# A change to a kernel

A Trainium2 kernel in Tile for eight cores. Each change is traced through the code before it is run; then its result is given, and at the end why.

## The reference

~~~python
import numpy as np
import jax
import jax.numpy as jnp
def _softmax(x, axis=-1):
    return jax.nn.softmax(x, axis=axis)
def _gelu(x):
    return jax.nn.gelu(x, approximate=True)
def _silu(x):
    return jax.nn.silu(x)
def _sigmoid(x):
    return jax.nn.sigmoid(x)
def _layernorm(x, axis=-1, eps=1e-05):
    m = jnp.mean(x, axis=axis, keepdims=True)
    v = jnp.var(x, axis=axis, keepdims=True)
    return (x - m) / jnp.sqrt(v + eps)
def _scatter_add(tgt, idx, src, axis=0):
    return tgt.at[idx].add(src)
def _segment_sum(src, seg, n):
    return jax.ops.segment_sum(src, seg, n)
kernel_name = 'mk_adj_resnorm_d1_adj_r2_84101d'
def setup_float32(seed: int=0):
    np.random.seed(seed)
    _w = jnp.asarray
    def _rec_inputs():
        import jax
        import jax.numpy as jnp
        _gk = jax.random.key(0)
        x = -0.0005207 + 1.001 * jax.random.normal(jax.random.fold_in(_gk, 1), (4096, 128), jnp.float32)
        _a = jax.random.bernoulli(jax.random.fold_in(_gk, 2), 0.00195312, (4096, 4096))
        _a = jnp.logical_or(_a, jnp.swapaxes(_a, -1, -2))
        _a = jnp.logical_or(_a, jnp.eye(4096, dtype=bool))
        _af = _a.astype(jnp.float32)
        _af = _af * jax.random.uniform(jax.random.fold_in(_gk, 3), (4096, 4096), jnp.float32, 0.05, 5.41998)
        adj = _af
        return (x, adj)
    x, adj = _rec_inputs()
    def _L0_gnn_setup():
        import jax, jax.numpy as jnp
        import numpy as np
        N = 4096
        C = 128
        key = jax.random.key(0)
        k1, k2, k3 = jax.random.split(key, 3)
        x = jax.random.normal(k1, (N, C), dtype=jnp.float32)
        evals = jax.random.uniform(k2, (N,), dtype=jnp.float32)
        evecs = jax.random.normal(k3, (N, N), dtype=jnp.float32)
        t = jnp.ones((1,), dtype=jnp.float32)
        return {'x': x, 'evals': evals, 'evecs': evecs, 't': t}
    _L0_gnn_all = _L0_gnn_setup()
    _L0_gnn_in = {k: v for k, v in _L0_gnn_all.items() if k in ('evals', 't')}
    del _L0_gnn_all
    return {'x': x, 'adj': adj, 'L0_gnn_evals': _L0_gnn_in['evals'], 'L0_gnn_t': _L0_gnn_in['t']}
def reference_float32(x, adj, L0_gnn_evals, L0_gnn_t):
    import jax
    import jax.numpy as jnp
    def _L0_gnn_ref(x, evals, evecs, t):
        import jax, jax.numpy as jnp
        import numpy as np
        N = 4096
        C = 128
        t_eff = jnp.clip(t[0], 1e-08, None)
        x_spec = jnp.einsum('nk,nc->kc', evecs, x)
        coefs = jnp.exp(-evals * t_eff)[:, None]
        out = jnp.einsum('nk,kc->nc', evecs, coefs * x_spec)
        return out
    x = _layernorm(x + _L0_gnn_ref(x, L0_gnn_evals, adj, L0_gnn_t), axis=-1)
    return x
_drawn_inputs = setup_float32
def setup_float32(seed=0):
    import zlib
    import numpy as np
    out = dict(_drawn_inputs(seed))
    spreads = {}
    factors = {}
    for name, (base, spread) in spreads.items():
        noise = np.random.default_rng([zlib.crc32(name.encode()), seed]).standard_normal(out[name].shape)
        drawn = base * np.exp(spread * noise) if base else spread * noise
        out[name] = jnp.asarray(drawn.astype(out[name].dtype))
    for name, factor in factors.items():
        out[name] = (out[name] * factor).astype(out[name].dtype)
    return out
def setup_inputs():
    return {k: jnp.asarray(v).astype(jnp.bfloat16) for k, v in setup_float32(0).items()}
def reference(**inputs):
    out = reference_float32(**{k: v.astype(jnp.float32) for k, v in inputs.items()})
    return jax.tree.map(lambda v: v.astype(jnp.bfloat16), out)
~~~

## The kernel

This version passes the check below.

~~~python
from concourse import mybir, bass
from concourse import masks
from concourse.libnrt import PhysicalAddress, get_dma_mask_from_physical, logical_to_physical_core_id
FP32 = mybir.dt.float32
BF16 = mybir.dt.bfloat16
ACT = mybir.ActivationFunctionType
ALU = mybir.AluOpType
ET = mybir.EngineType
def input_shard_spec():
    return {
        "x": (("core_a", "core_b"), None),
        "adj": (("core_a", "core_b"), "hbm"),
        "L0_gnn_evals": ("hbm",),
    }
def peer(arm, rank):
    lg = arm.logical - arm.logical % 8 + rank
    phys = logical_to_physical_core_id(lg, arm.node_id_4, trn_type="TRN2")
    return PhysicalAddress.from_phys(phys), get_dma_mask_from_physical(arm.pa.phys, phys)
def engines_of(mask, lo, n):
    found = [e for e in range(16) if mask >> e & 1][lo:lo + n]
    assert len(found) == n
    return sum(1 << e for e in found)
def kernel(tc, ins, outs):
    nc = tc.nc
    x, adj, ev, t = ins["x"], ins["adj"], ins["L0_gnn_evals"], ins["L0_gnn_t"]
    out = outs[0]
    PSUM = bass.MemoryType.PSUM
    K = [512, 512, 512, 512]
    BASE = [0, 512, 1024, 1536]
    NT = [k // 128 for k in K]
    NG = len(K)
    with (
        tc.tile_pool(name="big", bufs=1) as big,
        tc.tile_pool(name="stream", bufs=16) as stream,
        tc.tile_pool(name="ps_x", bufs=1, space=PSUM) as ps_x,
        tc.tile_pool(name="ps_y", bufs=1, space=PSUM) as ps_y,
        tc.tile_pool(name="ps_o", bufs=1, space=PSUM) as ps_o,
    ):
        av = adj.rearrange("(p i w) k -> p w i k", i=2, w=4)
        tb = big.tile([8, 1], BF16, name="tb")
        evs = big.tile([8, 256], BF16, name="evs")
        x_sb = big.tile([128, 2, 4, 128], BF16, name="x_sb")
        nc.scalar.dma_start(out=evs[:], in_=ev.rearrange("(g k) -> g k", g=8))
        nc.scalar.dma_start(out=tb[:], in_=t[:].unsqueeze(0).broadcast_to([8, 1]))
        def load(g, jx):
            k, nw = K[g], 512 // K[g]
            at = stream.tile([128, nw, 2, k], BF16, name="a")
            if nw == 1:
                for i in range(2):
                    nc.sync.dma_start(out=at[:, 0, i], in_=av[:, jx, i, BASE[g]:BASE[g] + k])
            else:
              for w in range(nw):
                nc.sync.dma_start(out=at[:, w], in_=av[:, jx * nw + w, :, BASE[g]:BASE[g] + k])
            return at
        ident = big.tile([128, 128], BF16, name="ident")
        masks.make_identity(nc, ident[:])
        sel = big.tile([128, 4, 32], BF16, name="sel")
        nc.gpsimd.memset(sel[:], 0.0)
        for q in range(4):
            nc.gpsimd.affine_select(out=sel[:], in_=sel[:], compare_op=ALU.not_equal, fill=1.0,
                                    base=-32 * q, pattern=[[0, 4], [-1, 32]], channel_multiplier=1)
        center = big.tile([128, 128], BF16, name="center")
        nc.gpsimd.tensor_scalar(out=center[:], in0=ident[:], scalar1=-1.0 / 128, scalar2=None, op0=ALU.add)
        halves = big.tile([128, 32], BF16, name="halves")
        nc.gpsimd.tensor_scalar(out=halves[:], in0=sel[:, 0, :], scalar1=0.5, scalar2=None, op0=ALU.mult)
        identf = big.tile([8, 8], FP32, name="identf")
        nc.gpsimd.tensor_copy(identf[:], ident[0:8, 0:8])
        mine = [big.tile([128, NT[g], 128], BF16, name=f"mine{g}") for g in range(NG)]
        two = [0, 1, 2, 3]
        got = [big.tile([128, 4 if g in two else 3, K[g] // 4 if g in two else K[g]], BF16, name=f"got{g}") for g in range(NG)]
        half = [big.tile([128, 2, K[g] // 4 if g in two else K[g]], BF16, name=f"half{g}") for g in range(NG)]
        own_y = {g: big.tile([128, 128], BF16, name=f"own_y{g}") for g in two}
        both = [big.tile([128, NT[g], 128], BF16, name=f"both{g}") for g in range(NG)]
        yrep = [[[big.tile([128, NT[g] // 2, 2, 128], BF16, name=f"yrep{g}_{b}_{h}") for h in range(2)] for b in range(2)] for g in range(NG)]
        T = [big.tile([128, K[g] // 64, 4, 32, 2], FP32, name=f"T{g}") for g in range(NG)]
        part = [big.tile([128, 2, 2, 2, 64], BF16, name=f"part{h}") for h in range(3)]
        recv = [big.tile([128, 2, 2, 128], BF16, name=f"recv{h}") for h in range(3)]
        every = [big.tile([128, 8, 256], BF16, name=f"every{h}") for h in range(2)]
        res = [big.tile([128, 256], BF16, name=f"res{h}") for h in range(2)]
        coef = big.tile([128, 2, 8], FP32, name="coef")
        xs_ps = [None] * NG
        y_ps = {}
        with (
            tc.manual_schedule(engines={ET.PE, ET.DVE, ET.Activation, ET.Pool, ET.SP}),
            tc.collective(replica_groups=[list(range(8))], sems=15,
                          shared_outs=[*(both[g][:] for g in two), *(r[:] for r in got), *(r[:] for r in recv),
                                       *(e[:] for e in every)]) as cc,
        ):
            RS, AG = cc.sems[0:4], dict(zip(two, cc.sems[4:8]))
            PAIR, GATHER, LOCAL, LAST = cc.sems[8:11], cc.sems[11:13], cc.sems[13], cc.sems[14]
            zero = big.tile([128, 512], BF16, name="zero")
            nc.vector.memset(zero[:], 0.0)
            eps = big.tile([128, 1], FP32, name="eps")
            nc.vector.memset(eps[:], 1e-5)
            A = [ps_o.tile([128, 256], FP32, name=f"o{a}") for a in range(4)]
            B = []
            def warm(n, start=True):
                for _ in range(n):
                    nc.tensor.matmul(A[0][:], lhsT=zero[:, 0:128], rhs=zero[:, 0:256], start=start, stop=start, skip_group_check=True)
            a_sb = {}
            nc.sync.dma_start(out=x_sb[:].rearrange("p i w c -> p (i w c)"), in_=x.rearrange("(p n) c -> p (n c)", p=128))
            for g in range(NG):
                for jx in range(K[g] // 128):
                    a_sb[g, jx] = load(g, jx)
            def s1(g, jx):
                a = a_sb[g, jx]
                nw = 512 // K[g]
                hn = NT[g] // 2
                if jx == 0:
                    xs_ps[g] = [ps_x.tile([128, NT[g] // 2, 128], FP32, name=n) for n in ("xsA", "xsB")]
                for w in range(nw):
                    for i in range(2):
                        for tau in range(NT[g]):
                            k0 = tau // 2 * 256 + tau % 2
                            nc.tensor.matmul(xs_ps[g][tau // hn][:, tau % hn, :], lhsT=a[:, w, i, k0:k0 + 255:2], rhs=x_sb[:, i, jx * nw + w, :],
                                             start=(jx == 0 and w == 0 and i == 0 and tau % hn == 0),
                                             stop=(jx == 4 // nw - 1 and w == nw - 1 and i == 1), skip_group_check=True)
            def turn(g, jx):
                a, nw = a_sb[g, jx], 512 // K[g]
                for w in range(nw):
                    src = a[:, w].rearrange("p i k -> p (i k)").bitcast(FP32).rearrange("p (i q u) -> p i q u", i=2, u=32)
                    nc.vector.transpose(T[g][:, :, jx * nw + w, :, :].rearrange("p q m i -> p i q m"), src)
            def scale_a(g):
                hn, b = NT[g] // 2, BASE[g] // 256
                for tau in range(hn):
                    nc.scalar.activation(out=mine[g][:, tau, :], in_=xs_ps[g][0][:, tau, :], func=ACT.Copy,
                                         scale=coef[:, tau % 2, b:b + 1])
            def scale_d(g):
                hn, b = NT[g] // 2, BASE[g] // 256
                if hn == 2:
                    cf = coef[:, :, b + 1:b + 2].broadcast_to([128, 2, 128])
                    nc.vector.tensor_tensor(out=mine[g][:, 2:4, :], in0=xs_ps[g][1][:], in1=cf, op=ALU.mult)
                else:
                    nc.vector.tensor_scalar(out=mine[g][:, 1, :], in0=xs_ps[g][1][:, 0, :], scalar1=coef[:, 1, b:b + 1], scalar2=None, op0=ALU.mult)
            def fused(make, sem, local, with_self=True):
                for arm in tc.SwitchCoreId([ET.Pool], n=256):
                    me = arm.logical % 8
                    own = me >> 1
                    cross = peer(arm, me ^ 4)[1]
                    sends = []
                    for d in range(4):
                        if d == 0 and not with_self:
                            continue
                        pa, mask = peer(arm, me ^ 2 * d)
                        lo, n = ((4, 4), (0, 4) if with_self else (0, 8), (0, 4), (4, 4))[d]
                        engines = engines_of(mask & ~cross if d < 2 else cross, lo, n)
                        src, dst = make(own, d)
                        sends.append(bass.RemoteDMATransfer(
                            dma_engine_mask=engines, srcs=[src],
                            dsts=[bass.Dst(dst, rid=pa.rid, pnc=pa.pnc, write_sem=sem.sem)]))
                    cc.remote_dma_fused(sends, local_sem=local)
            def scatter(g):
                fused(lambda own, d: (mine[g][:, own ^ d, :], got[g][:, own, :]), RS[g], LOCAL)
                cc.wait_inc(RS[g], 16, acquire=[got[g][:]])
            def add_own(g):
                nc.vector.tensor_add(half[g][:], got[g][:, 0:2, :], got[g][:, 2:4, :])
                nc.vector.tensor_add(own_y[g][:], half[g][:, 0, :], half[g][:, 1, :])
            def allgather(g):
                fused(lambda own, d: (own_y[g][:], both[g][:, own, :]), AG[g], LOCAL)
                cc.wait_inc(AG[g], 16, acquire=[both[g][:]])
            def direct(g):
                fused(lambda own, d: (mine[g][:].rearrange("p e c -> p (e c)"), got[g][:, d - 1, :]), RS[g], LOCAL, with_self=False)
                cc.wait_inc(RS[g], 16, acquire=[got[g][:]])
            def add_all(g):
                nc.vector.tensor_add(half[g][:, 0, :], mine[g][:].rearrange("p e c -> p (e c)"), got[g][:, 0, :])
                nc.vector.tensor_add(half[g][:, 1, :], got[g][:, 1, :], got[g][:, 2, :])
                nc.vector.tensor_add(both[g][:].rearrange("p e c -> p (e c)"), half[g][:, 0, :], half[g][:, 1, :])
            def spread(g, b, late=False):
                n = NT[g] * 128
                for h in range(2):
                    if late:
                        y_ps[g, b, h] = ps_x.tile([128, n], FP32, name=("xsA", "xsB")[h])
                    else:
                        y_ps[g, b, h] = ps_y.tile([128, n], FP32, name=("yA", "yB")[h])
                    rows = slice(64 * b + 32 * h, 64 * b + 32 * h + 32)
                    nc.tensor.matmul(y_ps[g, b, h][:], lhsT=sel[rows].rearrange("p a i -> p (a i)"),
                                     rhs=both[g][rows, :, :].rearrange("p e c -> p (e c)"),
                                     start=True, stop=True, tile_position=(64 * b + 32 * h, 0), skip_group_check=True)
            def evac(g, b, h, copy):
                copy(yrep[g][b][h][:].rearrange("p q e c -> p (q e c)"), y_ps[g, b, h][:])
            def s2(g, b, cols, start=False, stop=False):
                dst = [B[a][:] for a in range(4)] if cols is HI else [A[a][:, cols] for a in range(4)]
                order = [(h, hq, e) for h in range(2) for hq in range(NT[g] // 2) for e in range(2)]
                for h, hq, e in order:
                    for a in range(4):
                        rows = slice(32 * a, 32 * a + 32)
                        m = T[g][rows, 4 * hq + 2 * b + h, :, :, :].rearrange("p w m i -> p (w m i)").bitcast(BF16)
                        nc.tensor.matmul(dst[a], lhsT=yrep[g][b][h][rows, hq, e, :], rhs=m[:, 2 * cols.start + e:2 * cols.stop:2],
                                         start=(start and (h, hq, e) == order[0]), stop=(stop and (h, hq, e) == order[-1]),
                                         tile_position=(32 * a, 0), skip_group_check=True)
            ALL, LO, HI = slice(0, 256), slice(0, 128), slice(128, 256)
            def pair(k, banks, lo):
                for a in range(4):
                    dst = part[k][:, a // 2, :, a % 2, :]
                    src = banks[a][:, lo:lo + 128].rearrange("p (w n) -> p w n", w=2)
                    if a % 2 == 0:
                        nc.vector.tensor_copy(dst, src)
                    else:
                        nc.scalar.copy(dst, src)
                for arm in tc.SwitchCoreId([ET.Pool], n=256):
                    me = arm.logical % 8
                    b = me & 1
                    sends = []
                    used = 0
                    for d in (1, 0):
                        pa, mask = peer(arm, me ^ d)
                        engines = engines_of(mask & ~used, 0, 8)
                        used |= engines
                        sends.append(bass.RemoteDMATransfer(
                            dma_engine_mask=engines, srcs=[part[k][:, b ^ d].rearrange("p w a n -> p (w a n)")],
                            dsts=[bass.Dst(recv[k][:, b].rearrange("p w n -> p (w n)"), rid=pa.rid, pnc=pa.pnc, write_sem=PAIR[k].sem)]))
                    cc.remote_dma_fused(sends, local_sem=LOCAL)
                cc.wait_inc(PAIR[k], 16, acquire=[recv[k][:]])
            def add_x():
                for w in range(4):
                    for i in range(2):
                        for a in range(4):
                            rows = slice(32 * a, 32 * a + 32)
                            nc.tensor.matmul(A[a][:, 64 * w + i:64 * w + 64:2], lhsT=x_sb[rows, i, w, :], rhs=halves[rows, :],
                                             start=(w == 0 and i == 0), stop=False, tile_position=(32 * a, 0), skip_group_check=True)
            acc = [None] * 4
            def total(w, tile):
                acc[w] = tile
                got_parts = [recv[k][:, q, w % 2, :] for k in ([0] if w < 2 else range(1, len(recv))) for q in range(2)]
                for i, p in enumerate(got_parts):
                    nc.tensor.matmul(tile, lhsT=p, rhs=center[:], start=(i == 0), stop=(i == len(got_parts) - 1))
            roots = {}
            def norm(h):
                sq = big.tile([128, 128], BF16, name=f"sq{h}")
                st = big.tile([128, 6], FP32, name=f"st{h}")
                ss = big.tile([128, 3], FP32, name=f"ss{h}")
                rs = big.tile([128, 2], FP32, name=f"rs{h}")
                nc.vector.bn_stats(st[:], acc[2 * h])
                nc.vector.bn_aggr(ss[:, 0:2], st[:])
                nc.scalar.activation(out=sq[:], in_=acc[2 * h + 1], func=ACT.Square, scale=128 ** -0.5, accum_out=ss[:, 2:3])
                roots[h] = rs
                nc.scalar.activation(out=rs[:], in_=ss[:, 1:3], func=ACT.Sqrt, bias=eps[:])
            def finish(h):
                rs = roots[h]
                nc.vector.reciprocal(rs[:], rs[:])
                nc.vector.tensor_scalar(out=res[h][:, 0:128], in0=acc[2 * h], scalar1=rs[:, 0:1], scalar2=None, op0=ALU.mult)
                nc.scalar.activation(out=res[h][:, 128:256], in_=acc[2 * h + 1], func=ACT.Copy, scale=rs[:, 1:2])
            ov = out.rearrange("(r m j) c -> m r (j c)", r=8, m=128)
            def gather(h):
                for arm in tc.SwitchCoreId([ET.Pool, ET.SP], n=256):
                    me = arm.logical % 8
                    if me == 0:
                        nc.sync.dma_start(out=ov[:, 0, 256 * h:256 * h + 256], in_=res[h][:])
                        cc.wait_inc(GATHER[h], 3 * 16 + 4 * 8, acquire=[every[h][:]])
                        nc.sync.dma_start(out=ov[:, 1:8, 256 * h:256 * h + 256], in_=every[h][:, 1:8, :])
                    else:
                        pa, mask = peer(arm, 0)
                        n = 16 if me < 4 else 8
                        cc.remote_dma(every[h][:, me, :], res[h][:], remote_sem=GATHER[h], pid=pa.pnc,
                                      routing_id=pa.rid, dma_engine_mask=engines_of(mask, 0, n), local_sem=LAST)
                        if h == 1:
                            cc.wait_inc(LAST, 2 * n, acquire_for_writing=[r[:] for r in res], block_collective=True)
            tf = big.tile([8, 1], FP32, name="tf")
            et = big.tile([8, 256], FP32, name="et")
            ex = big.tile([8, 256], FP32, name="ex")
            cps = ps_y.tile([128, 2, 8], FP32, name="yB")
            dummy = big.tile([8, 256], FP32, name="dummy")
            warm(15)
            nc.vector.tensor_scalar(out=tf[:], in0=tb[:], scalar1=1e-8, scalar2=None, op0=ALU.max)
            nc.vector.tensor_scalar(out=et[:], in0=evs[:], scalar1=tf[:], scalar2=None, op0=ALU.mult)
            nc.scalar.activation(out=ex[:], in_=et[:], func=ACT.Exp, scale=-1.0)
            s1(0, 0)
            for e in range(2):
                nc.tensor.matmul(cps[:, e, :], lhsT=ex[:, e::2], rhs=identf[:], start=True, stop=True)
            nc.scalar.copy(coef[:], cps[:])
            turn(0, 0)
            s1(0, 1)
            add_x()
            turn(0, 1)
            s1(0, 2)
            turn(0, 2)
            s1(0, 3)
            turn(0, 3)
            warm(4, False)
            scale_a(0)
            nc.scalar.activation(out=dummy[:], in_=ex[:], func=ACT.Sqrt)
            scale_d(0)
            turn(1, 0)
            s1(1, 0)
            turn(1, 1)
            s1(1, 1)
            turn(1, 2)
            s1(1, 2)
            scatter(0)
            turn(1, 3)
            s1(1, 3)
            warm(4, False)
            scale_d(1)
            scale_a(1)
            add_own(0)
            s1(2, 0)
            turn(2, 0)
            s1(2, 1)
            turn(2, 1)
            s1(2, 2)
            turn(2, 2)
            scatter(1)
            allgather(0)
            s1(2, 3)
            turn(2, 3)
            warm(1, False)
            scale_d(2)
            scale_a(2)
            spread(0, 0)
            add_own(1)
            s1(3, 0)
            evac(0, 0, 0, nc.scalar.copy)
            turn(3, 0)
            evac(0, 0, 1, nc.scalar.copy)
            s1(3, 1)
            turn(3, 1)
            spread(0, 1)
            scatter(2)
            turn(3, 2)
            allgather(1)
            s1(3, 2)
            evac(0, 1, 0, nc.scalar.copy)
            evac(0, 1, 1, nc.vector.tensor_copy)
            s1(3, 3)
            add_own(2)
            spread(1, 0)
            scale_a(3)
            scale_d(3)
            s2(0, 0, ALL)
            turn(3, 3)
            evac(1, 0, 0, nc.scalar.copy)
            allgather(2)
            scatter(3)
            evac(1, 0, 1, nc.scalar.copy)
            spread(1, 1, True)
            s2(0, 1, ALL)
            evac(1, 1, 0, nc.scalar.copy)
            evac(1, 1, 1, nc.vector.tensor_copy)
            add_own(3)
            spread(2, 0)
            spread(2, 1, True)
            s2(1, 0, ALL)
            evac(2, 0, 0, nc.scalar.copy)
            evac(2, 0, 1, nc.vector.tensor_copy)
            allgather(3)
            evac(2, 1, 0, nc.scalar.copy)
            evac(2, 1, 1, nc.vector.tensor_copy)
            s2(2, 0, ALL)
            s2(2, 1, ALL)
            spread(3, 0)
            spread(3, 1, True)
            s2(1, 1, ALL)
            evac(3, 0, 0, nc.scalar.copy)
            evac(3, 0, 1, nc.vector.tensor_copy)
            evac(3, 1, 0, nc.scalar.copy)
            evac(3, 1, 1, nc.vector.tensor_copy)
            s2(3, 0, LO)
            s2(3, 1, LO, stop=True)
            B.extend(ps_x.tile([128, 128], FP32, name=n) for n in ("xsA", "xsB"))
            B.extend(ps_y.tile([128, 128], FP32, name=n) for n in ("yA", "yB"))
            pair(0, A, 0)
            pair(1, A, 128)
            s2(3, 0, HI, start=True)
            sums = [ps_o.tile([128, 128], FP32, name=f"o{a}") for a in range(4)]
            total(0, sums[0][:])
            total(1, sums[1][:])
            norm(0)
            s2(3, 1, HI, stop=True)
            pair(2, B, 0)
            finish(0)
            gather(0)
            total(2, sums[2][:])
            total(3, sums[3][:])
            norm(1)
            finish(1)
            gather(1)
            cc.wait_inc(LOCAL, 11 * 16, block_collective=True,
                        acquire_for_writing=[*(m[:] for m in mine), *(y[:] for y in own_y.values()), *(p[:] for p in part)])
~~~

## The check

Each version is built for the chip and then run in the instruction-level simulator with its race detector on. The run must end, and the outputs must be finite and agree with the reference within bounds. A version can fail by a data race, a semaphore race, a deadlock, NaN or inf, wrong values, a read of memory that it has not written, or a refusal by the build. The simulator fills memory that was never written with NaN and refuses most reads of bytes that still belong to an earlier tile. Tile gives a tile its slot at its first write; tiles of one tag take their slots in the order in which the code first writes them, while other ready work may be reordered; a deadlock over slots is found when the kernel is built.

## Change 1, to the kernel above

~~~diff
--- before.py
+++ after.py
@@ -83,7 +83,7 @@
         with (
             tc.manual_schedule(engines={ET.PE, ET.DVE, ET.Activation, ET.Pool, ET.SP}),
             tc.collective(replica_groups=[list(range(8))], sems=15,
-                          shared_outs=[*(both[g][:] for g in two), *(r[:] for r in got), *(r[:] for r in recv),
+                          shared_outs=[*(both[g][:] for g in two if g not in (2, 3,)), *(yrep[g][b][h][:] for g in (2, 3,) for b in range(2) for h in range(2)), *(r[:] for r in got), *(r[:] for r in recv),
                                        *(e[:] for e in every)]) as cc,
         ):
             RS, AG = cc.sems[0:4], dict(zip(two, cc.sems[4:8]))
@@ -161,6 +161,26 @@
             def direct(g):
                 fused(lambda own, d: (mine[g][:].rearrange("p e c -> p (e c)"), got[g][:, d - 1, :]), RS[g], LOCAL, with_self=False)
                 cc.wait_inc(RS[g], 16, acquire=[got[g][:]])
+            REP = (2, 3)
+            def allgather_rep(g):
+                for arm in tc.SwitchCoreId([ET.Pool], n=256):
+                    me = arm.logical % 8
+                    own = me >> 1
+                    cross = peer(arm, me ^ 4)[1]
+                    sends = []
+                    for d in range(4):
+                        pa, mask = peer(arm, me ^ 2 * d)
+                        lo, n = ((4, 4), (0, 4), (0, 4), (4, 4))[d]
+                        engines = engines_of(mask & ~cross if d < 2 else cross, lo, n)
+                        pieces = []
+                        for b in range(2):
+                            for h in range(2):
+                                dsts = [bass.Dst(yrep[g][b][h][32 * a:32 * a + 32, own // 2, own % 2, :], rid=pa.rid, pnc=pa.pnc,
+                                                 write_sem=AG[g].sem) for a in range(4)]
+                                pieces.append(([own_y[g][64 * b + 32 * h:64 * b + 32 * h + 32, :]], dsts))
+                        sends.append(bass.RemoteDMATransfer(dma_engine_mask=engines, pieces=pieces))
+                    cc.remote_dma_fused(sends, local_sem=LOCAL)
+                cc.wait_inc(AG[g], 64, acquire=[yrep[g][b][h][:] for b in range(2) for h in range(2)])
             def add_all(g):
                 nc.vector.tensor_add(half[g][:, 0, :], mine[g][:].rearrange("p e c -> p (e c)"), got[g][:, 0, :])
                 nc.vector.tensor_add(half[g][:, 1, :], got[g][:, 1, :], got[g][:, 2, :])
@@ -329,7 +349,7 @@
             s2(0, 0, ALL)
             turn(3, 3)
             evac(1, 0, 0, nc.scalar.copy)
-            allgather(2)
+            allgather_rep(2)
             scatter(3)
             evac(1, 0, 1, nc.scalar.copy)
             spread(1, 1, True)
@@ -337,23 +357,11 @@
             evac(1, 1, 0, nc.scalar.copy)
             evac(1, 1, 1, nc.vector.tensor_copy)
             add_own(3)
-            spread(2, 0)
-            spread(2, 1, True)
             s2(1, 0, ALL)
-            evac(2, 0, 0, nc.scalar.copy)
-            evac(2, 0, 1, nc.vector.tensor_copy)
-            allgather(3)
-            evac(2, 1, 0, nc.scalar.copy)
-            evac(2, 1, 1, nc.vector.tensor_copy)
+            allgather_rep(3)
             s2(2, 0, ALL)
             s2(2, 1, ALL)
-            spread(3, 0)
-            spread(3, 1, True)
             s2(1, 1, ALL)
-            evac(3, 0, 0, nc.scalar.copy)
-            evac(3, 0, 1, nc.vector.tensor_copy)
-            evac(3, 1, 0, nc.scalar.copy)
-            evac(3, 1, 1, nc.vector.tensor_copy)
             s2(3, 0, LO)
             s2(3, 1, LO, stop=True)
             B.extend(ps_x.tile([128, 128], FP32, name=n) for n in ("xsA", "xsB"))
@@ -361,12 +369,12 @@
             pair(0, A, 0)
             pair(1, A, 128)
             s2(3, 0, HI, start=True)
+            s2(3, 1, HI, stop=True)
+            pair(2, B, 0)
             sums = [ps_o.tile([128, 128], FP32, name=f"o{a}") for a in range(4)]
             total(0, sums[0][:])
             total(1, sums[1][:])
             norm(0)
-            s2(3, 1, HI, stop=True)
-            pair(2, B, 0)
             finish(0)
             gather(0)
             total(2, sums[2][:])
~~~

### Trace

1. The diff, in order.
 - `shared_outs`: drops `both[2]` and `both[3]`, adds eight tiles `yrep[2..3][b][h]`.
 - New `allgather_rep(g)`: on Pool, sends `own_y[g]` in four pieces of four destinations straight into peers' `yrep`, with `write_sem=AG[g].sem`, then waits for 64.
 - `allgather(2)` becomes `allgather_rep(2)`.
 - `spread(2,*)`, `spread(3,*)` and their eight `evac` calls go; `allgather(3)` becomes `allgather_rep(3)`.
 - `s2(3, 1, HI, stop=True)` and `pair(2, B, 0)` move ahead of the allocation of `sums` and of `total(0)`, `total(1)`, `norm(0)`.

2. Do the bytes land where `spread` and `evac` put them? `sel[p,a,i]` is 1 where p − 32q − i is 0 for some q, so i = p mod 32 for every a. The old matmul over `rows = 64b+32h .. +32` therefore gave partition 32a+i the row 64b+32h+i of `both`, and `evac` stored it as `p (q e c)`, with slot tau = 2q+e. The new code copies `own_y[g][64b+32h:+32, :]` to `yrep[g][b][h][32a:32a+32, own // 2, own % 2, :]`. First case, b=0 h=0 own=0: rows 0..31 go to partitions 0..31, 32..63, 64..95, 96..127 at (0,0). Middle, b=0 h=1 own=2: rows 32..63 go to (1,0), tau 2. Last, b=1 h=1 own=3: rows 96..127 go to (1,1), tau 3. `NT[g] // 2` is 2, so the indices are in range. The values were bf16 multiplied by 1.0 through fp32 and cast back; a direct copy gives the same.

3. Are all of `yrep`'s bytes written? Peers are `me ^ 2*d`, d=0..3, all of one parity, with four distinct `me >> 1`. Each fills one (q,e) slot on all 128 partitions for each b and h. Four slots × 256 B = 1024 B, the whole row of the tile. No two senders overlap, and within a sender the sixteen destinations are disjoint, so no element is named twice.

4. Who reads before the data arrive? `s2(2,0,ALL)` and `s2(2,1,ALL)` read `yrep[2]`, `s2(3,*)` read `yrep[3]`. The line `cc.wait_inc(AG[g], 64, acquire=[yrep[g][b][h][:] ...])` covers all four tiles and stands earlier in both cases. Nothing else writes these tiles now that the `evac` calls for g=2,3 are gone, and they have their own names in `big` with `bufs=1`. A fast peer can write early without harming anything, since nothing reads them earlier and they are in `shared_outs`.

5. Does 64 equal the increments? In the old form each transfer had one destination on 4 engines, with four senders: 4×4 = 16, matching `wait_inc(AG[g], 16)`. The Trainium skill's DMA page says each participating engine posts its own ordered increment after its data. Now each piece has four destinations, each carrying the semaphore. One closing increment per destination position per engine gives 4 senders × 4 engines × 4 = 64. The same 64 results if each of the sixteen destinations is one increment per sender. Counting every destination of every piece on every engine would give 256, and then 64 could pass early. The expansion of `pieces` is not printed; the printed constant fits the first two counts, and no printed line contradicts it.

6. Does the final `cc.wait_inc(LOCAL, 11 * 16, ...)` still hold? Fused calls: four `scatter`, two `allgather`, two `allgather_rep`, three `pair` = 11. Each uses 16 engines in total (4+4+4+4, or 8+8). With one local increment per engine per transfer, 176 is unchanged. This treats a transfer with pieces as one unit, as step 5 does. `own_y` stays in the acquire list.

7. Engine masks: `((4,4),(0,4),(0,4),(4,4))` equals the tuple of `fused` with `with_self=True`; d<2 uses `mask & ~cross` and d≥2 uses `cross`. The four groups are the same as before. Sources and destinations are SBUF, partition starts are multiples of 32, and partitions are stepped through dim 0 only. Each row is 256 B, contiguous. Write descriptors: 4 transfers × 16 × 32 rows = 2048, or 128 per engine, where the old gather had 32. The skill's warning of overflow on the Pool queue concerns a 16 KiB carveout per partition; at 16 B each, 128 write descriptors per engine are modest.

8. Does `both[2]` or `both[3]` have a reader left? Only `spread` reads them, and only `spread(0,*)` and `spread(1,*)` remain; their `both` tiles are still shared. The tiles for g=2,3 are never touched, and SBUF demand does not rise.

9. PSUM tags after the removals. `xsA/xsB`: `xs_ps[3]`, then `spread(1,1,True)`, then `B[0..1]`. `yA/yB`: `spread(0,0)`, `spread(0,1)`, `spread(1,0)`, then `B[2..3]`. `spread(1,1)` is evacuated by `evac(1,1,0)` on ACT and `evac(1,1,1)` on DVE before `s2(3,0,HI)` in the code, and `evac(1,0,*)` frees the other pair. First writes keep code order.

10. Could the move of `pair(2)` deadlock? PE order is now `s2(3,0,HI)`, `s2(3,1,HI)`, `total(0)`, `total(1)`. Neither `s2` needs `sums` or `recv`. `pair(2)`'s copies on DVE and ACT wait only for B; its sends follow the sends of pairs 0 and 1 on Pool; all cores send before waiting on `PAIR[2]`. `sums` takes banks o0..o3 after `pair(0)` and `pair(1)` have read A, both earlier on DVE and ACT. `total(0)` needs `recv[0]` only. No backward edge arises.

11. Accumulation: `s2(3,0,HI,start=True)` opens B and `s2(3,1,HI,stop=True)` closes it, now with nothing between. Each `a` has its own bank, as these separate row tiles, with no wait between them, require. `s2(2,*)` and `s2(1,1)` continue A without start. The sums are complete: g=0,1,2 with ALL, g=3 split into LO and HI.

12. `part[2]` is a tile of its own, so moving `pair(2)` ahead of the totals overwrites nothing. `finish(0)` still follows `norm(0)`, and `gather(0)` follows `finish(0)`.

13. Weighing. Layout, coverage, tags, engine order and the local count all close. The riskiest new access is PE's read of `yrep[2]` in `s2(2, 0, ALL)`, closed by the wait for 64 with its acquire list; the remaining doubt is how pieces expand into increments, where 64 is the consistent count. The forecast is that the version passes; if it fails, an early or never-met AG wait is the likeliest cause.

Verdict before the run: it passes the check (chance of passing: 71 in 100).

### Result

The version passed the check.

## Why change 1 passed

A near version failed with a semaphore race:

~~~text
concourse.bass_interp.WorkerRaceCondition: Worker process crashed during simulation: 1 (exit code 1), 2 (exit code 1), 3 (exit code 1), 4 (exit code 1), 5 (exit code 1), 6 (exit code 1), 7 (exit code 1), 8 (exit code 1)
[cut]
~~~

From that version to this one:

~~~diff
--- before.py
+++ after.py
@@ -181,5 +181,5 @@
                         sends.append(bass.RemoteDMATransfer(dma_engine_mask=engines, pieces=pieces))
                     cc.remote_dma_fused(sends, local_sem=LOCAL)
-                cc.wait_inc(AG[g], 16, acquire=[yrep[g][b][h][:] for b in range(2) for h in range(2)])
+                cc.wait_inc(AG[g], 64, acquire=[yrep[g][b][h][:] for b in range(2) for h in range(2)])
             def add_all(g):
                 nc.vector.tensor_add(half[g][:, 0, :], mine[g][:].rearrange("p e c -> p (e c)"), got[g][:, 0, :])
~~~

The change could most easily have broken at the count in `cc.wait_inc(AG[g], 64, acquire=[yrep[g][b][h][:] ...])`. That line executes nothing on an engine. It declares how far `AG[g]` will rise, and this core's later reads of the four `yrep` tiles, such as `s2(2, 0, ALL)`, wait for that count.

Each sender now sends each receiver four pieces of four destinations, all with `write_sem=AG[g].sem`, on four engines. Four senders that each add 16 make 64. The old `allgather` had one destination on four engines per sender: 4 × 4 = 16.

The near version differs only in keeping 16. It was reported as `WorkerRaceCondition` on workers 1 to 8; the printed message names no pair. Since the version that declares 64 runs to the end without a race, 48 of the 64 increments were then undeclared: the reads of `yrep` were released at 16, and nothing ordered the rest after the wait or after the increments that it counted, which the detector reports.

The rule that the declared count must cover every increment that is ordered neither after the wait nor after the increments it counts comes from the tools' settled behaviour. How `pieces` splits into 16 per sender is not printed; the pair of runs supports a total of 64. The Trainium skill's DMA page agrees that only the full count means all data landed.

On a chip. No chip run of this version is shown, and a pass in the simulator leaves that open.

The trace in hindsight. The forecast was right. Step 5 decided it: it compared 4 × 4 = 16 for `allgather` with 64 for `allgather_rep`, and step 13 named the wait as the weak point. Step 5 rested on a guess, since "The expansion of `pieces` is not printed"; the result rules out its alternative of 256, but does not choose between its two ways to 64. Step 6 leaned on the same guess for 11 × 16 = 176 on `LOCAL`, which the pass supports. Step 7's figure of 128 descriptors per engine also depends on an unprinted expansion, and no printed run measures it.

To carry over. When a remote send is split into several pieces or destinations that carry the same `write_sem`, recount the increments over all senders and compare them with the declared `wait_inc`; a constant carried over from the unsplit send can leave increments that nothing orders after the wait or after the increments it counted.
